# A change to a kernel

A Trainium2 kernel in raw Bass. Each change is traced through the code before it is run; then its result is given, and at the end why.

## The inputs

From the reference program:

~~~python
kernel_name = 'mk_perceiver_d4_seqx_r8_930c6c'
~~~

The reference program's inputs, by name, type and shape:

~~~text
x: float32 [32, 32, 128]
ctx_1024: float32 [32, 257, 128]
mask_SxS2_bk0: bool [32, 257]
L0_xattn_Wq_w: float32 [128, 128]
L0_xattn_Wq_b: float32 [128]
L0_xattn_Wkv_w: float32 [8, 128, 32]
L0_xattn_Wkv_b: float32 [8, 32]
L0_xattn_Wo_w: float32 [128, 128]
L0_xattn_Wo_b: float32 [128]
L0_attn_qkv_w: float32 [128, 384]
L0_attn_qkv_b: float32 [384]
L0_attn_out_w: float32 [128, 128]
L0_attn_out_b: float32 [128]
L0_ffn_rhs: float32 [128, 128]
L1_xattn_Wq: float32 [128, 128]
L1_xattn_Wkv: float32 [128, 256]
L1_attn_Wqk: float32 [128, 128]
L1_attn_bqk: float32 [128]
L1_attn_gamma: float32 [2, 128]
L1_attn_beta: float32 [2, 128]
L1_attn_Wv: float32 [128, 128]
L1_attn_bv: float32 [128]
L1_attn_rel_emb: float32 [32, 1]
L1_ffn_ln1_w: float32 [128]
L1_ffn_ln1_b: float32 [128]
L1_ffn_q_w: float32 [128, 128]
L1_ffn_q_b: float32 [128]
L1_ffn_k_w: float32 [128, 128]
L1_ffn_k_b: float32 [128]
L1_ffn_v_w: float32 [128, 128]
L1_ffn_v_b: float32 [128]
L1_ffn_o_w: float32 [128, 128]
L1_ffn_o_b: float32 [128]
L1_ffn_ln2_w: float32 [128]
L1_ffn_ln2_b: float32 [128]
L1_ffn_router_w: float32 [128, 16]
L1_ffn_fc1_w: float32 [16, 128, 512]
L1_ffn_fc1_b: float32 [16, 512]
L1_ffn_fc2_w: float32 [16, 512, 128]
L1_ffn_fc2_b: float32 [16, 128]
L2_xattn_W_ih: float32 [512, 256]
L2_xattn_W_hh: float32 [512, 128]
L2_xattn_b_ih: float32 [512]
L2_xattn_b_hh: float32 [512]
L2_xattn_Wq: float32 [128, 128]
L2_xattn_Wout: float32 [128, 256]
L2_xattn_b_out: float32 [128]
L2_attn_W_kv_down: float32 [128, 128]
L2_attn_W_k_up: float32 [128, 128]
L2_attn_W_v_up: float32 [128, 128]
L2_attn_W_q: float32 [128, 128]
L2_attn_W_q_rope: float32 [128, 32]
L2_attn_W_k_rope: float32 [128, 32]
L2_attn_W_o: float32 [128, 128]
L2_ffn_wq: float32 [128, 128]
L2_ffn_bq: float32 [128]
L2_ffn_wk: float32 [128, 128]
L2_ffn_bk: float32 [128]
L2_ffn_wv: float32 [128, 128]
L2_ffn_bv: float32 [128]
L2_ffn_wo: float32 [128, 128]
L2_ffn_bo: float32 [128]
L2_ffn_ln1_g: float32 [128]
L2_ffn_ln1_b: float32 [128]
L2_ffn_ln2_g: float32 [128]
L2_ffn_ln2_b: float32 [128]
L2_ffn_wr: float32 [128, 8]
L2_ffn_w1: float32 [8, 128, 512]
L2_ffn_b1: float32 [8, 512]
L2_ffn_w2: float32 [8, 512, 128]
L2_ffn_b2: float32 [8, 128]
L3_xattn_Wq: float32 [128, 128]
L3_xattn_bq: float32 [128]
L3_xattn_Wk: float32 [128, 128]
L3_xattn_bk: float32 [128]
L3_xattn_Wv: float32 [128, 128]
L3_xattn_bv: float32 [128]
L3_attn_Wq: float32 [128, 128]
L3_attn_Wk: float32 [128, 128]
L3_attn_Wv: float32 [128, 128]
L3_attn_Wo: float32 [128, 128]
L3_ffn_gate: float32 [128, 8]
L3_ffn_W1: float32 [8, 128, 256]
L3_ffn_b1: float32 [8, 256]
L3_ffn_W2: float32 [8, 256, 128]
L3_ffn_b2: float32 [8, 128]
~~~

## The kernel

This version passes the check below. Parts that the changes do not touch are left out, as marked.

~~~python
from contextlib import ExitStack
import numpy as np
import concourse.bass as bass
from concourse import mybir
F32 = mybir.dt.float32
BF16 = mybir.dt.bfloat16
ALU = mybir.AluOpType
ACT = mybir.ActivationFunctionType
AX = mybir.AxisListType
P = 128
D = 128
BATCH = 32
SEQ = 32
KEYS = 257
# ... lines 15 to 17 left out
BANK = 512
GROUP = BANK // P
GROUPS = TILES // GROUP
KCH = 86
# ... lines 22 to 30 left out
FIRST = 1
# ... lines 32 to 40 left out
        rows = 4 * dk
# ... lines 42 to 54 left out
    inv = (1.0 / 10000.0 ** (np.arange(0, 32, 2, dtype=np.float32) / 32)).astype(np.float32)
# ... lines 56 to 58 left out
    inv = (10000.0 ** (-np.arange(0, 8, 2, dtype=np.float32) / 8)).astype(np.float32)
# ... lines 60 to 142 left out
    rows = np.zeros((BATCH, 3 * KCH, D), np.float32)
    rows[:, :KEYS] = ctx
    return rows.reshape(BATCH, 3, KCH, D).transpose(2, 0, 1, 3)
class Env:
    def __init__(self, nc, stack):
        self.nc, self.stack, self.n, self.next_sem = nc, stack, 0, FIRST_SEM
    def sb(self, stack, name, shape, dt=F32):
        self.n += 1
        return stack.enter_context(self.nc.sbuf_tensor(f"{name}_{self.n}", shape, dt))
    def sem(self, stack, name):
        self.n += 1
        self.next_sem += 1
        return stack.enter_context(self.nc.semaphore(f"{name}_{self.n}", num=self.next_sem - 1))
# ... lines 156 to 162 left out
    def w(self, name):
        a, b = self.wcols[name]
        return self.W[:, a:b]
# ... lines 166 to 168 left out
    def bank(self, b, n=BANK):
        return self.PS[:, b, 0:n]
def head_start(env, semaphores):
    with env.nc.Block() as block:
        @block.sync
        def _(sp):
            for sem in semaphores:
                sp.sem_inc(sem, FIRST)
def keep_busy(env, n, bank=7):
    for _ in range(n):
        env.nc.tensor.matmul(env.bank(bank), env.c("ident"), env.C[:, 0:BANK], start=True, stop=True)
# ... lines 180 to 182 left out
def over(ap, axis, shape):
    return ap.unsqueeze(axis).broadcast_to(shape)
def norm_transpose(env, src, turned, keep=None, scale=None, shift=None, onward=None):
# ... lines 186 to 232 left out
                                        env.c("ident")).then_inc(tile_turned, 1)
# ... lines 234 to 253 left out
def self_attention(env, layer, R, qsrc, kvsrc, scale, causal=False, biases=True, rope=None, qk_rope=False):
# ... lines 255 to 258 left out
    spread, ident = env.c("spread8"), env.c("ident")
    PS = env.PS
    SCORES, TURNED, SUMS = ((0, 1), (2, 3)), (4, 5), (6, 7)
    UNITS = 2 * GROUPS
# ... lines 263 to 270 left out
        top = env.sb(s, "top", [P, UNITS, 2, GROUP, 4])
        inv = env.sb(s, "inv", [P, UNITS, 32])
# ... lines 273 to 286 left out
        S = {n: env.sem(s, n) for n in names}
# ... lines 288 to 359 left out
                def weigh(u):
                    g, half = u // 2, u % 2
                    if u == 0:
                        pe.wait_ge(S["act_values"], 1)
                        pe.wait_ge(S["dve_values"], 1)
                        pe.wait_ge(S["keys_ready"], 2)
                        pe.wait_ge(S["q_ready"], 2)
                    if u >= 2:
                        pe.wait_ge(S["att_ready"], u - 1)
                    for c in range(2):
                        pe.wait_ge(S["probsT_ready"], 2 * u + c + 1)
                        for t in range(GROUP):
                            at = (t * 2 + c) * 4 * E1
                            for b in range(PER_TILE):
                                last = nc.tensor.matmul(PS[32 * b:32 * b + 32, SUMS[half], at:at + 4 * E1],
                                                        probsT[:, u, c * GROUP + t, 32 * b:32 * b + 32],
                                                        v[:, b, g * GROUP + t, 2 * half + c, :, :], start=True, stop=True)
                    last.then_inc(S["weighed"], 1)
# ... lines 378 to 456 left out
                def exp(u):
                    act.wait_ge(S["shifted"], u + 1)
                    nc.scalar.activation(sc[:, u, :, :, :, :], sc[:, u, :, :, :, :], ACT.Exp, scale=scale
                                         ).then_inc(S["exped"], 1)
                def turned(u):
                    for c in range(2):
                        act.wait_ge(S["turned"], 2 * u + c + 1)
                        nc.scalar.copy(probsT[:, u, c * GROUP:(c + 1) * GROUP, :],
                                       PS[:, TURNED[c], :].rearrange("p (t r) -> p t r", t=GROUP)
                                       ).then_inc(S["probsT_ready"], 1)
# ... lines 467 to 548 left out
                    nc.vector.tensor_tensor(R[:, :, :], R[:, :, :], over(w("ob"), 1, [P, TILES, D]), ALU.add)
# ... lines 550 to 576 left out
def cross_attention(env, layer, X, ctxT, qT, dk, scale, biases):
    nc = env.nc
    env.stage()
    rows = 4 * dk
# ... lines 581 to 583 left out
    spread, own, fold, ident = env.c(f"spread{dk}"), env.c(f"own_head{dk}"), env.c("fold"), env.c("ident")
    PS = env.PS
    PADDED = 3 * KCH
    bank_of = lambda k, i: 4 * (k % 2) + i
    SUMS, INV, KEY, VALUE = 0, 1, 2, 3
# ... lines 589 to 593 left out
        probs = [env.sb(s, f"probs{y}", [P, n_c, PADDED]) for y in range(2)]
        probsT = [env.sb(s, f"probsT{y}", [KCH, n_c, 3, P]) for y in range(2)]
        ntop = [env.sb(s, f"minus_top{y}", [P, n_c]) for y in range(2)]
        total = [env.sb(s, f"total{y}", [P, n_c]) for y in range(2)]
        inv = [env.sb(s, f"inv{y}", [P, n_c]) for y in range(2)]
# ... lines 599 to 606 left out
        S = {n: env.sem(s, n) for n in names}
# ... lines 608 to 660 left out
                def weigh(k):
                    pe.wait_ge(S["dve_probsT"], (k + 1) * (n_c - 1))
                    pe.wait_ge(S["act_probsT"], k + 1)
                    for i in range(3):
                        for c in range(n_c):
                            last = nc.tensor.matmul(PS[row(c), bank_of(k, SUMS), 0:P], v[k % 2][:, i, row(c)],
                                                    probsT[k % 2][:, c, i, :], start=i == 0, stop=i == 2)
                    last.then_inc(S["weighed"], 1)
                    pe.wait_ge(S["inv_ready"], k + 1)
                    for c in range(n_c):
                        last = nc.tensor.matmul(PS[row(c), bank_of(k, INV), 0:SEQ], inv_own[k % 2][:, c, :], fold,
                                                start=True, stop=True)
                    last.then_inc(S["inv_turned"], 1)
# ... lines 674 to 702 left out
                def exp(k):
                    for c in range(n_c):
                        act.wait_ge(S["top_ready"], k * (n_c // 2) + c // 2 + 1)
                        nc.scalar.activation(probs[k % 2][:, c, 0:KEYS], PS[:, bank_of(k, c), 0:KEYS], ACT.Exp,
                                             bias=ntop[k % 2][:, c:c + 1], accum_out=total[k % 2][:, c:c + 1]
                                             ).then_inc(S["exped"], 1)
# ... lines 709 to 732 left out
                def turned(k, c):
                    dve.wait_ge(S["turned"], k * n_c + c + 1)
                    nc.vector.tensor_copy(probsT[k % 2][:, c, :, :],
                                          PS[0:KCH, bank_of(k, c), 0:3 * P].rearrange("p (i r) -> p i r", r=P)
                                          ).then_inc(S["dve_probsT"], 1)
# ... lines 738 to 766 left out
                    nc.vector.tensor_tensor(X[:, :, :], X[:, :, :], over(w("ob"), 1, [P, TILES, D]), ALU.add)
# ... lines 768 to 782 left out
def single_cross_attention(env, layer, X, ctxT, ctx_rows, rows_loaded, qT, mask, scale):
# ... lines 784 to 786 left out
    ident = env.c("ident")
    PS = env.PS
    SCORES, TURNED, SUMS, BACK, OUT = (0, 1), (2, 3), (4, 5), 6, 7
    Q, QB = (2, 3), 4
    PADDED = 3 * KCH
    with ExitStack() as s:
# ... lines 793 to 795 left out
        probs = [env.sb(s, f"probs{y}", [P, PADDED]) for y in range(2)]
        probsT = [env.sb(s, f"probsT{y}", [KCH, 3, P]) for y in range(2)]
        ntop = env.sb(s, "minus_top", [P, TILES])
        total = env.sb(s, "total", [P, TILES])
        inv = env.sb(s, "inv", [P, TILES])
        cx = [env.sb(s, f"ctx_sum{y}", [P, D]) for y in range(2)]
# ... lines 802 to 804 left out
        S = {n: env.sem(s, n) for n in names}
        with nc.Block() as block:
# ... lines 807 to 828 left out
                def weigh(t):
                    pe.wait_ge(S["probsT_ready"], t + 1)
                    if t == 0:
                        pe.wait_ge(S["qb_ready"], 1)
                        pe.wait_ge(rows_loaded, LOADED)
                    if t >= 2:
                        pe.wait_ge(S["cx_ready"], t - 1)
                    for i in range(3):
                        for j in range(PER_TILE):
                            r = slice(32 * j, 32 * j + 32)
                            last = nc.tensor.matmul(PS[r, SUMS[t % 2], 0:D], probsT[t % 2][:, i, r],
                                                    ctx_rows[:, t * PER_TILE + j, i, :], start=i == 0, stop=i == 2)
                    last.then_inc(S["weighed"], 1)
# ... lines 842 to 874 left out
                def exp(t):
                    act.wait_ge(S["top_ready"], t + 1)
                    if t >= 2:
                        act.wait_ge(S["turned"], t - 1)
                    nc.scalar.activation(probs[t % 2][:, :], sc[t % 2][:, :], ACT.Exp, bias=ntop[:, t:t + 1],
                                         accum_out=total[:, t:t + 1]).then_inc(S["exped"], 1)
# ... lines 881 to 903 left out
            def _(dve):
                def top(t):
                    dve.wait_ge(S["scored"], t + 1)
                    if t >= 2:
                        dve.wait_ge(S["exped"], t - 1)
                    nc.vector.scalar_tensor_tensor(sc[t % 2][:, 0:KEYS], PS[:, SCORES[t % 2], 0:KEYS], qb[:, t:t + 1],
                                                   mask[:, :], ALU.add, ALU.add).then_inc(S["biased"], 1)
                    dve.drain()
                    nc.vector.tensor_reduce(ntop[:, t:t + 1], sc[t % 2][:, 0:KEYS], AX.X, ALU.max, negate=True
                                            ).then_inc(S["top_ready"], 1)
                def turned(t):
                    dve.wait_ge(S["turned"], t + 1)
                    if t >= 2:
                        dve.wait_ge(S["weighed"], t - 1)
                    nc.vector.tensor_copy(probsT[t % 2][:, :, :],
                                          PS[0:KCH, TURNED[t % 2], 0:3 * P].rearrange("p (i r) -> p i r", r=P)
                                          ).then_inc(S["probsT_ready"], 1)
                    nc.vector.reciprocal(inv[:, t:t + 1], total[:, t:t + 1])
# ... lines 922 to 940 left out
def int8_matmul(env, X, z):
    nc = env.nc
    env.stage()
    PS = env.PS
    WT = env.w("L0f_T")
    ident = env.c("ident")
# ... lines 947 to 958 left out
        S = {n: env.sem(s, n) for n in names}
# ... lines 960 to 1017 left out
def laplacian_attention(env, X, zT, bias_in, bias_placed):
    nc = env.nc
    env.stage()
    PS = env.PS
    mu, std = float(np.sqrt(0.5)), float(np.sqrt(0.25 * np.pi))
    w = lambda n: env.w("L1a_" + n)
    SCORES, OUT = 4, (6, 7)
    blocks = [P, TILES, SEQ]
    with ExitStack() as s:
        bias = env.sb(s, "bias", [P, SEQ])
# ... lines 1028 to 1034 left out
        inv = env.sb(s, "inverse", blocks)
        cum = env.sb(s, "gelu", blocks)
        weights = env.sb(s, "weights_by_tile", [P, TILES, PER_TILE, SEQ])
        names = ("qk_projected", "qk_swished", "qk_ready", "v_projected", "v_biased", "v_ready", "scored", "sim_ready",
                 "gelu_ready", "weights_ready", "weighed")
        S = {n: env.sem(s, n) for n in names}
# ... lines 1041 to 1112 left out
def route(env, gates, gatesT, zT, router, n_experts, capacity, floor, factor, places=None):
    nc = env.nc
    env.stage()
    PS = env.PS
# ... lines 1117 to 1122 left out
        pr = env.sb(s, "probs", full)
# ... lines 1124 to 1126 left out
        S = {n: env.sem(s, n) for n in names}
# ... lines 1128 to 1220 left out
def experts(env, acc, zT, gates, gatesT, dram, b2, n_experts, hidden, func):
    nc = env.nc
    env.stage()
    PS = env.PS
    n_f = hidden // P
    cols = hidden + n_f * D + n_f
    units = 2 * n_f
    with ExitStack() as s:
# ... lines 1229 to 1232 left out
        S = {n: env.sem(s, n) for n in names}
        loaded = [env.sem(s, f"expert_loaded{i}") for i in range(2)]
        head_start(env, [S[n] for n in ("fc2_done", "hidden_ready", "added")])
        with nc.Block() as block:
# ... lines 1237 to 1245 left out
            def _(pe):
# ... lines 1247 to 1252 left out
                with pe.Fori(0, n_experts // 2) as i:
                    for x in range(2):
# ... lines 1255 to 1267 left out
                        for t in range(TILES):
# ... lines 1269 to 1272 left out
                            else:
                                pe.wait_ge(S["added"], FIRST + e * TILES)
# ... lines 1275 to 1280 left out
            def _(act):
                with act.Fori(0, n_experts // 2) as i:
                    for x in range(2):
                        e = i * 2 + x
                        act.wait_ge(loaded[x], i * 16 + 16)
                        act.wait_ge(S["fc2_done"], FIRST + i * 2 * TILES)
                        for u in range(units):
                            half, f = u // n_f, u % n_f
                            act.wait_ge(S["fc1_done"], e * units + u + 1)
                            nc.scalar.activation(h[x][:, f, half * BANK:(half + 1) * BANK], PS[:, u % 4, :], func,
                                                 bias=wt[x][:, hidden + n_f * D + f:hidden + n_f * D + f + 1]
                                                 ).then_inc(S["hidden_ready"], 1)
            @block.gpsimd
            def _(pool):
                with pool.Fori(0, n_experts // 2) as i:
                    for x in range(2):
                        pool.wait_ge(S["added"], FIRST + i * 2 * TILES)
# ... lines 1298 to 1300 left out
            def _(dve):
# ... lines 1302 to 1305 left out
                with dve.Fori(0, n_experts // 2) as i:
                    for x in range(2):
                        e = i * 2 + x
                        dve.wait_ge(S["gate_copied"], e + 1)
                        for t in range(TILES):
                            dve.wait_ge(S["fc2_done"], FIRST + e * TILES + t + 1)
# ... lines 1312 to 1314 left out
def dispatched_experts(env, acc, z, scale, shift, gates, gatesT, places, dram, b2, n_experts, hidden, func):
    nc = env.nc
    env.stage()
    PS = env.PS
    n_f = hidden // P
    cols = hidden + n_f * D + n_f
    XIN, Y, HIDDEN, BACK, OUT = 0, 1, 2, (3, 4), (5, 6)
    half_tiles = TILES // 2
    with ExitStack() as s:
# ... lines 1324 to 1327 left out
        h = env.sb(s, "hidden", [P, n_f, P])
# ... lines 1329 to 1333 left out
        S = {n: env.sem(s, n) for n in names}
        loaded = [env.sem(s, f"expert_loaded{i}") for i in range(2)]
        head_start(env, [S[n] for n in ("gated", "added")])
# ... lines 1337 to 1342 left out
        with nc.Block() as block:
# ... lines 1344 to 1352 left out
            def _(pe):
# ... lines 1354 to 1359 left out
                def turn(x):
                    for t in range(TILES):
                        last = nc.tensor.transpose(PS[:, BACK[t // half_tiles], t % half_tiles * P:(t % half_tiles + 1) * P],
                                                   slot_of[x][:, t, :], env.c("ident"))
                        if t % half_tiles == half_tiles - 1:
                            last.then_inc(S["turned"], 1)
# ... lines 1366 to 1372 left out
                def step(pair, e, x, after):
# ... lines 1374 to 1386 left out
                    pe.wait_ge(S["gated"], FIRST + e * 2)
# ... lines 1388 to 1403 left out
            def _(act):
                def arrive(e, x):
# ... lines 1406 to 1408 left out
                    act.wait_ge(S["turned"], e * 2 + 1)
                    nc.scalar.copy(slot_ofT[x][:, 0:BANK], env.bank(BACK[0])).then_inc(S["first_turned_copied"], 1)
                    act.wait_ge(S["fc1_done"], e + 1)
                    for f in range(n_f):
                        at = hidden + n_f * D + f
                        last = nc.scalar.activation(h[:, f, :], PS[:, HIDDEN, f * P:(f + 1) * P], func,
                                                    bias=wt[x][:, at:at + 1])
# ... lines 1416 to 1423 left out
            def _(dve):
                def know_slots(e, x):
                    mine = places[:, :, bass.ds(e, 1)] if not isinstance(e, int) else places[:, :, e:e + 1]
# ... lines 1427 to 1429 left out
                def second_back(e, x):
                    dve.wait_ge(S["turned"], e * 2 + 2)
                    nc.vector.tensor_copy(slot_ofT[x][:, BANK:2 * BANK], env.bank(BACK[1])
                                          ).then_inc(S["second_turned_copied"], 1)
                def step(pair, e, x, after):
# ... lines 1435 to 1440 left out
                    for half in range(2):
# ... lines 1442 to 1444 left out
                        dve.wait_ge(S["added"], FIRST + e * 2)
                        nc.vector.tensor_tensor(gated[half][:, :, :], env.bank(OUT[half]).rearrange("p (t d) -> p t d", d=D),
                                                gate.broadcast_to([P, half_tiles, D]), ALU.mult).then_inc(S["gated"], 1)
# ... lines 1448 to 1456 left out
            def _(pool):
                def step(pair, e, x, after):
                    for half in range(2):
                        mine = acc[:, half * half_tiles:(half + 1) * half_tiles, :]
                        pool.wait_ge(S["gated"], FIRST + e * 2 + half + 1)
                        nc.gpsimd.tensor_tensor(mine, mine, gated[half][:, :, :], ALU.add).then_inc(S["added"], 1)
# ... lines 1463 to 1468 left out
            for o in others:
                nc.vector.tensor_tensor(X[:, :, :], X[:, :, :], o[:, :, :], ALU.add)
                dve.drain()
def context_lstm(env, X, zT, ctxT):
    nc = env.nc
    env.stage()
    PS = env.PS
    w = lambda n: env.w("L2x_" + n)
# ... lines 1477 to 1519 stand in the diff
                nc.vector.tensor_scalar(w_h[:, 0:3 * P], w("hh")[:, 0:3 * P], 0.25, None, ALU.mult)
                nc.vector.tensor_scalar(w_h[:, 3 * P:4 * P], w("hh")[:, 3 * P:4 * P], 0.5, None, ALU.mult)
                nc.vector.tensor_scalar(w_a[:, 0:3 * P], w("iha")[:, 0:3 * P], 0.5, None, ALU.mult)
                nc.vector.tensor_copy(w_a[:, 3 * P:4 * P], w("iha")[:, 3 * P:4 * P])
                nc.vector.tensor_scalar(w_o[:, :], w("oh"), 0.5, None, ALU.mult)
# ... lines 1525 to 1540 stand in the diff
                    dve.wait_ge(S["rows_done"], n + 1)
# ... lines 1542 to 1548 stand in the diff
                    for b in (2 * n, 2 * n + 1):
                        if b >= 3:
                            pe.wait_ge(S["keys_ready"], b - 2)
                        nc.tensor.matmul(PS[:, b % 3, 0:KEYS], w("q"), ctxT[:, b, :], start=True, stop=True
                                         ).then_inc(S["keys_done"], 1)
                    if n >= 2:
                        pe.wait_ge(S["rows_ready"], n)
                    for x in range(4):
                        last = nc.tensor.matmul(PS[:, 6 + n % 2, x * D:(x + 1) * D],
# ... lines 1558 to 1566 stand in the diff
                    for half in range(2):
                        n = 2 * i + half
                        if n >= 3:
                            pe.wait_ge(S["gx_ready"], n - 2)
                        nc.tensor.matmul(PS[:, n % 3, :], w("ihx")[:, i * P:(i + 1) * P],
                                         zT[:, half * BANK:(half + 1) * BANK], start=True, stop=True
                                         ).then_inc(S["gx_done"], 1)
            @block.scalar
            def _(act):
                for b in range(BATCH):
                    act.wait_ge(S["keys_done"], b + 1)
                    nc.scalar.activation(keysT[:, b, :], PS[:, b % 3, 0:KEYS], ACT.Copy, scale=0.5
                                         ).then_inc(S["keys_ready"], 1)
                act.wait_ge(S["weights_ready"], 1)
                for i in range(4):
                    for half in range(2):
                        n = 2 * i + half
                        b = slice(half * BATCH // 2, (half + 1) * BATCH // 2)
                        act.wait_ge(S["gx_done"], n + 1)
                        nc.scalar.activation(gx[:, 0:SEQ, i, b].rearrange("p t b -> p b t"),
# ... lines 1587 to 1592 stand in the diff
                def by_columns(bank, cols, lhsT, rhs, start, stop):
                    for c in range(4):
# ... lines 1595 to 1743 stand in the diff
                flat = outs[:, :, :].rearrange("p b t -> p (b t)")
                for t in range(TILES):
                    last = nc.tensor.transpose(PS[:, 6 + t // 4, (t % 4) * P:(t % 4 + 1) * P],
                                               flat[:, t * P:(t + 1) * P], ident)
                last.then_inc(S["outs_turned"], 1)
            @block.vector
            def _(dve):
# ... lines 1751 to 1753 left out
def perceiver(nc, dram, wcols, ccols, x_in, out):
    with ExitStack() as top:
        env = Env(nc, top)
        env.wcols, env.ccols = wcols, ccols
        env.W = env.sb(top, "weights", [P, dram["weights"].shape[1]])
        env.C = env.sb(top, "constants", [P, dram["constants"].shape[1]])
        env.PS = top.enter_context(nc.psum_tensor("banks", [P, 8, BANK], F32))
        X = env.sb(top, "X", [P, TILES, D])
        zT = env.sb(top, "zT", [P, TOKENS])
        ctx_flat = env.sb(top, "ctxT", [P, BATCH * KEYS + 1])
        ctxT = ctx_flat[:, 0:BATCH * KEYS].rearrange("p (b k) -> p b k", k=KEYS)
        mask_in = env.sb(top, "mask_words", [P, KEYS, 2], mybir.dt.int32)
        mask = env.sb(top, "mask", [P, KEYS])
        env.same_place = env.sb(top, "same_place", [P, P], BF16)
        env.later = env.sb(top, "later_masked", [P, SEQ], BF16)
        env.v_own = env.sb(top, "v_own", [P, PER_TILE, TILES, 4, 4, E1])
# ... lines 1770 to 1774 left out
        x_loaded, ctx_loaded, rest_loaded, rows_loaded, buckets_loaded, bias_summed, bias_copied, \
            bias_stored, bias_placed, stored = (
            top.enter_context(nc.semaphore(n))
            for n in ("x_loaded", "ctx_loaded", "rest_loaded", "rows_loaded", "buckets_loaded", "bias_summed",
                      "bias_copied", "bias_stored", "bias_placed", "stored"))
        with nc.Block() as block:
            @block.sync
            def _(sp):
# ... lines 1783 to 1785 left out
                sp.dma_start(env.W[:, 0:first], dram["weights"][:, 0:first]).then_inc(x_loaded, 16)
                sp.dma_start(ctxT, dram["ctxT"]).then_inc(ctx_loaded, 16)
                sp.dma_start(env.W[:, first:], dram["weights"][:, first:]).then_inc(rest_loaded, 16)
# ... lines 1789 to 1852 left out
        def mixture(layer, n, hidden, capacity, func, scale, causal):
            eps = float(np.finfo(np.float32).eps)
            with ExitStack() as s:
                Y = env.sb(s, "Y", [P, TILES, D])
                acc = env.sb(s, "acc", [P, TILES, D])
                gates = env.sb(s, "gates", [P, TILES, n])
# ... lines 1859 to 1892 left out
        def level3():
            norm_transpose(env, X, zT)
            self_attention(env, "L3a_", X, zT, zT, 8 ** -0.5, causal=True, biases=False, rope="pair")
            with ExitStack() as s:
                acc = env.sb(s, "acc", [P, TILES, D])
                gates = env.sb(s, "gates", [P, TILES, 8])
# ... lines 1899 to 1910 left out
def kernel(**inputs):
# ... lines 1912 to 1914 left out
    weights, tables = packed_weights(inputs), constants()
# ... lines 1916 to 1920 left out
        return where, np.concatenate(list(parts.values()), axis=1)
    wcols, weights = columns(weights)
    ccols, tables = columns(tables)
    ctx = np.asarray(inputs["ctx_1024"])
    ctxT, ctx_rows = ctx.transpose(2, 0, 1), chunked_rows(ctx)
# ... lines 1926 to 1940 left out
~~~

## The check

Each version is built for the chip and then run in the instruction-level simulator with its race detector on. The run must end, and the outputs must be finite and agree with the reference within bounds. A version can fail by a data race, a semaphore race, a deadlock, NaN or inf, wrong values, a read of memory that it has not written, or a refusal by the build. The simulator fills memory that was never written with NaN and refuses most reads of bytes that still belong to an earlier tile.

## Change 1, to the kernel above

~~~diff
--- before.py
+++ after.py
@@ -1477,43 +1477,42 @@
     ident = env.c("ident")
     own_row = env.c("own_row").rearrange("p (i m) -> p i m", i=8)
     batch_of_row = env.c("batch_of_row")
-    GATES, CTX, OUT = (0, 7), 5, 6
-    TURNED, SCORES = (1, 2), (3, 4)
-    HALF = 4
+    GATES, CTX, SCORES, OUT, TURNED = (0, 7), (5, 1), (3, 4), 6, 2
+    HALF, OWN = 4, BATCH // 2
     with ExitStack() as s:
         keysT = env.sb(s, "scored_ctxT", [P, BATCH, KEYS])
         rows = env.sb(s, "projected_ctx", [P, BATCH, 2, D])
-        lastrow = env.sb(s, "projected_ctx_last", [P, D])
-        gx = env.sb(s, "gates_of_x", [P, SEQ + 1, 4, BATCH])
+        lastrow = [env.sb(s, f"projected_ctx_last{x}", [P, D]) for x in range(2)]
+        gx = env.sb(s, "gates_of_x", [P, SEQ, 4, BATCH])
         w_a = env.sb(s, "w_attn", [P, 4 * P])
         w_h = env.sb(s, "w_hidden", [P, 4 * P])
         w_o = env.sb(s, "w_out_hidden", [P, P])
         gb = env.sb(s, "gate_bias", [P, 4])
         outs = env.sb(s, "outs", [P, BATCH, SEQ])
-        attn = env.sb(s, "attn", [P, BATCH])
-        h2 = env.sb(s, "h2", [P, BATCH])
-        c2 = env.sb(s, "c2", [P, BATCH])
-        gt = env.sb(s, "gates_tanh", [P, 4, BATCH])
-        u = env.sb(s, "in_part", [P, BATCH])
-        f = env.sb(s, "kept_part", [P, BATCH])
-        tc = env.sb(s, "tanh_c", [P, BATCH])
-        gate_spread = env.sb(s, "out_gate_spread", [P, 4, 8, 8])
-        hbd = env.sb(s, "h_spread", [P, 4, 8, 8])
+        outs_by_half = outs[:, :, :].rearrange("p (j x i) t -> p j x i t", x=2, i=HALF)
+        h2 = [env.sb(s, f"h2{x}", [P, OWN]) for x in range(2)]
+        c2 = [env.sb(s, f"c2{x}", [P, OWN]) for x in range(2)]
+        gt = [env.sb(s, f"gates_tanh{x}", [P, 4, OWN]) for x in range(2)]
+        u = [env.sb(s, f"in_part{x}", [P, OWN]) for x in range(2)]
+        f = [env.sb(s, f"kept_part{x}", [P, OWN]) for x in range(2)]
+        tc = [env.sb(s, f"tanh_c{x}", [P, OWN]) for x in range(2)]
+        gate_spread = [env.sb(s, f"out_gate_spread{x}", [P, 4, HALF, HALF]) for x in range(2)]
+        hbd = [env.sb(s, f"h_spread{x}", [P, 4, HALF, HALF]) for x in range(2)]
         ntop = [env.sb(s, f"minus_top{x}", [P, 1]) for x in range(2)]
         total = [env.sb(s, f"total{x}", [P, 1]) for x in range(2)]
         inv = [env.sb(s, f"inv{x}", [P, 1]) for x in range(2)]
         probs = [env.sb(s, f"probs{x}", [P, KEYS]) for x in range(2)]
-        pT = [env.sb(s, f"probsT_spread{x}", [P, 2, 4, HALF, 8]) for x in range(2)]
-        share = env.sb(s, "inv_of_row", [P, 4, 8])
-        in_half = [env.sb(s, f"row_in_half{x}", [P, 1]) for x in range(2)]
-        last_prob = [env.sb(s, f"last_prob{x}", [P, 1]) for x in range(2)]
-        cx = env.sb(s, "ctx_sum", [P, D])
+        pT = [env.sb(s, f"probsT_spread{x}", [P, 2, 4, HALF, HALF]) for x in range(2)]
+        share = [env.sb(s, f"inv_of_row{x}", [P, 4, HALF]) for x in range(2)]
+        cx = [env.sb(s, f"ctx_sum{x}", [P, D]) for x in range(2)]
+        turner = env.sb(s, "turner", [P, 4, HALF, HALF])
+        mine = env.sb(s, "own_column", [P, 4, HALF, HALF])
+        row_of = batch_of_row.rearrange("p (j i) -> p j i", i=8)[:, :, 0:HALF]
         names = ("weights_ready", "gx_done", "gx_ready", "keys_done", "keys_ready", "rows_done", "rows_ready",
                  "gates_done", "tanh_ready", "c_ready", "tanh_c_ready", "h_ready", "h_spread", "scored",
                  "top_ready", "exped", "turned", "pT_ready", "summed", "cx_ready",
                  "out_done", "attn_ready", "outs_turned")
         S = {n: env.sem(s, n) for n in names}
-        head_start(env, [S["attn_ready"]])
         with nc.Block() as block:
             @block.vector
             def _(dve):
@@ -1525,16 +1524,16 @@
                 nc.vector.tensor_tensor(gb[:, :], w("bih"), w("bhh"), ALU.add)
                 dve.drain()
                 nc.vector.tensor_scalar(gb[:, 0:3], gb[:, 0:3], 0.5, None, ALU.mult).then_inc(S["weights_ready"], 1)
+                nc.vector.tensor_copy(mine[:, :, :, :], over(own_row[:, 0:HALF, 0:HALF], 1, [P, 4, HALF, HALF]))
+                dve.drain()
+                nc.vector.tensor_tensor(turner[:, :, :, :], row_of.unsqueeze(3).broadcast_to([P, 4, HALF, HALF]),
+                                        mine[:, :, :, :], ALU.mult)
                 for x in range(2):
-                    of_half = batch_of_row.rearrange("p (j i) -> p j i", i=8)[:, :, HALF * x:HALF * (x + 1)]
-                    nc.vector.tensor_reduce(in_half[x][:, :], of_half, AX.XY, ALU.add)
-                nc.vector.memset(attn[:, :], 0.0)
-                nc.vector.memset(h2[:, :], 0.0)
-                nc.vector.memset(c2[:, :], 0.0)
-                nc.vector.memset(gx[:, SEQ, :, :], 0.0)
+                    nc.vector.memset(h2[x][:, :], 0.0)
+                    nc.vector.memset(c2[x][:, :], 0.0)
                 nc.vector.memset(PS[:, SCORES[0], :], 0.0)
                 nc.vector.memset(PS[:, SCORES[1], :], 0.0)
-                nc.vector.memset(PS[:, CTX, :], 0.0)
+                nc.vector.memset(PS[:, CTX[0], :], 0.0)
                 dve.drain()
                 dve.sem_inc(S["rows_ready"], 1)
                 for n in range(BATCH // 2):
@@ -1542,7 +1541,8 @@
                     nc.vector.tensor_copy(rows[:, 2 * n:2 * n + 2, :, :].rearrange("p b c d -> p (b c d)"),
                                           PS[:, 6 + n % 2, :]).then_inc(S["rows_ready"], 1)
                 dve.wait_ge(S["rows_done"], BATCH // 2 + 1)
-                nc.vector.tensor_copy(lastrow[:, :], PS[:, CTX, 0:D])
+                for x in range(2):
+                    nc.vector.tensor_copy(lastrow[x][:, :], PS[:, CTX[0], x * D:(x + 1) * D])
             @block.tensor
             def _(pe):
                 for n in range(BATCH // 2):
@@ -1558,9 +1558,11 @@
                                                 ctxT[:, 2 * n + x // 2, x % 2 * P:(x % 2 + 1) * P], w("oc"),
                                                 start=True, stop=True)
                     last.then_inc(S["rows_done"], 1)
-                for j in range(4):
-                    last = nc.tensor.matmul(PS[32 * j:32 * j + 8, CTX, 0:D], ctxT[:, 8 * j:8 * j + 8, KEYS - 1],
-                                            w("oc"), start=True, stop=True)
+                for x in range(2):
+                    for j in range(4):
+                        b = 8 * j + HALF * x
+                        last = nc.tensor.matmul(PS[32 * j:32 * j + HALF, CTX[0], x * D:(x + 1) * D],
+                                                ctxT[:, b:b + HALF, KEYS - 1], w("oc"), start=True, stop=True)
                 last.then_inc(S["rows_done"], 1)
                 pe.wait_ge(S["keys_ready"], BATCH)
                 for i in range(4):
@@ -1587,6 +1589,8 @@
                                              PS[:, n % 3, :].rearrange("p (b t) -> p b t", t=SEQ), ACT.Identity,
                                              bias=gb[:, i:i + 1], scale=0.5 if i < 3 else 1.0
                                              ).then_inc(S["gx_ready"], 1)
+        def nth(t, x):
+            return 2 * t + x + 1
         with nc.Block() as block:
             @block.tensor
             def _(pe):
@@ -1595,149 +1599,168 @@
                         r = slice(32 * c, 32 * c + 32)
                         last = nc.tensor.matmul(PS[r, bank, cols], lhsT[:, r], rhs, start=start, stop=stop)
                     return last
-                def gates_of_x(t, bank):
-                    nc.tensor.matmul(PS[:, bank, 0:4 * BATCH], ident,
-                                     gx[:, bass.ds(t, 1), :, :].rearrange("p o g b -> p (o g b)"),
-                                     start=True, stop=False)
-                def gates_of(weights, state, i, bank, last=False):
-                    return by_columns(bank, slice(i * BATCH, (i + 1) * BATCH), weights[:, i * P:(i + 1) * P],
-                                      state[:, :], False, last)
+                def gates_of(weights, state, x, stop):
+                    for i in range(4):
+                        last = by_columns(GATES[x], slice(i * OWN, (i + 1) * OWN), weights[:, i * P:(i + 1) * P], state,
+                                          False, stop and i == 3)
+                    return last
+                def gates_of_x(t, x):
+                    of_step = gx[:, t, :, :].rearrange("p g (j x i) -> p g j x i", x=2, i=HALF)[:, :, :, x, :]
+                    nc.tensor.matmul(PS[:, GATES[x], 0:4 * OWN], ident, of_step, start=True, stop=False)
+                def of_hidden(t, x):
+                    pe.wait_ge(S["h_ready"], nth(t, x))
+                    by_columns(OUT, slice(x * OWN, (x + 1) * OWN), w_o[:, :], h2[x][:, :], True, False)
+                    if t + 1 < SEQ:
+                        gates_of_x(t + 1, x)
+                        gates_of(w_h, h2[x][:, :], x, False)
+                def out(t, x):
+                    pe.wait_ge(S["cx_ready"], nth(t, x))
+                    by_columns(OUT, slice(x * OWN, (x + 1) * OWN), cx[x][:, :],
+                               share[x][:, :, :].rearrange("p j i -> p (j i)"), False, True
+                               ).then_inc(S["out_done"], 1)
+                def gates_of_attn(t, x):
+                    pe.wait_ge(S["attn_ready"], nth(t - 1, x))
+                    if t < SEQ:
+                        gates_of(w_a, outs_by_half[:, :, x, :, t - 1], x, True).then_inc(S["gates_done"], 1)
                 def score(x, i):
                     for j in range(4):
-                        last = nc.tensor.matmul(PS[32 * j:32 * j + 8, SCORES[x], 0:KEYS], hbd[:, j, HALF * x + i, :],
+                        last = nc.tensor.matmul(PS[32 * j:32 * j + HALF, SCORES[x], 0:KEYS], hbd[x][:, j, i, :],
                                                 keysT[:, 8 * j + HALF * x + i, :], start=i == 0, stop=i == HALF - 1)
                     return last
-                def turn_probs(x):
+                def turn_probs(t, x):
+                    pe.wait_ge(S["exped"], nth(t, x))
                     for c in range(2):
-                        last = nc.tensor.transpose(PS[:, TURNED[x], c * P:(c + 1) * P],
-                                                   probs[x][:, c * P:(c + 1) * P], ident)
+                        last = nc.tensor.matmul(PS[:, TURNED, c * 4 * OWN:(c + 1) * 4 * OWN],
+                                                probs[x][:, c * P:(c + 1) * P],
+                                                turner[:, :, :, :].rearrange("p j i m -> p (j i m)"), start=True, stop=True)
+                    last.then_inc(S["turned"], 1)
+                def weigh(x, n):
+                    c, i = n // HALF, n % HALF
+                    for j in range(4):
+                        last = nc.tensor.matmul(PS[32 * j:32 * j + HALF, CTX[x], 0:D], pT[x][:, c, j, i, :],
+                                                rows[:, 8 * j + HALF * x + i, c, :], start=n == 0, stop=n == 2 * HALF - 1)
                     return last
-                def weigh(x, c, i):
-                    for j in range(4):
-                        last = nc.tensor.matmul(PS[32 * j:32 * j + 8, CTX, 0:D], pT[x][:, c, j, i, :],
-                                                rows[:, 8 * j + HALF * x + i, c, :],
-                                                start=x + i + c == 0, stop=x * c * i == HALF - 1)
-                    return last
-                gates_of_x(0, GATES[0])
-                for i in range(4):
-                    gates_of(w_h, h2, i, GATES[0])
-                for t, (now, then) in enumerate((GATES, GATES[::-1]) * (SEQ // 2)):
-                    pe.wait_ge(S["attn_ready"], FIRST + t)
-                    for i in range(4):
-                        last = gates_of(w_a, attn, i, now, last=i == 3)
-                    last.then_inc(S["gates_done"], 1)
-                    gates_of_x(t + 1, then)
-                    nc.tensor.matmul(PS[:, TURNED[0], :], ident, zT[:, 0:BANK],
-                                     start=True, stop=True)
-                    pe.wait_ge(S["h_spread"], t * 2 + 1)
+                for x in range(2):
+                    gates_of_x(0, x)
+                    gates_of(w_h, h2[x][:, :], x, True).then_inc(S["gates_done"], 1)
+                for t in range(SEQ):
+                    pe.wait_ge(S["h_spread"], nth(t, 0))
                     for i in range(HALF):
                         last = score(0, i)
                     last.then_inc(S["scored"], 1)
-                    pe.wait_ge(S["h_spread"], t * 2 + 2)
+                    pe.wait_ge(S["h_spread"], nth(t, 1))
                     for i in range(HALF - 1):
                         score(1, i)
-                    pe.wait_ge(S["exped"], t * 2 + 1)
-                    turn_probs(0).then_inc(S["turned"], 1)
+                    turn_probs(t, 0)
                     score(1, HALF - 1).then_inc(S["scored"], 1)
-                    pe.wait_ge(S["pT_ready"], t * 4 + 1)
-                    for i in range(HALF):
-                        weigh(0, 0, i)
-                    pe.wait_ge(S["pT_ready"], t * 4 + 2)
-                    for i in range(HALF // 2):
-                        weigh(0, 1, i)
-                    pe.wait_ge(S["exped"], t * 2 + 2)
-                    turn_probs(1).then_inc(S["turned"], 1)
-                    for i in range(HALF // 2, HALF):
-                        weigh(0, 1, i)
-                    for c in range(2):
-                        pe.wait_ge(S["pT_ready"], t * 4 + 2 + c + 1)
-                        for i in range(HALF):
-                            last = weigh(1, c, i)
+                    of_hidden(t, 0)
+                    pe.wait_ge(S["pT_ready"], nth(t, 0))
+                    for n in range(5):
+                        weigh(0, n)
+                    turn_probs(t, 1)
+                    for n in range(5, 2 * HALF):
+                        last = weigh(0, n)
                     last.then_inc(S["summed"], 1)
-                    pe.wait_ge(S["h_ready"], t + 1)
-                    by_columns(OUT, slice(0, BATCH), w_o[:, :], h2[:, :], True, False)
-                    gates_of(w_h, h2, 0, then)
-                    pe.wait_ge(S["cx_ready"], t + 1)
-                    by_columns(OUT, slice(0, BATCH), cx[:, :], share[:, :, :].rearrange("p j i -> p (j i)"),
-                               False, True).then_inc(S["out_done"], 1)
-                    for i in range(1, 4):
-                        gates_of(w_h, h2, i, then)
-                nc.tensor.matmul(PS[:, GATES[0], 0:1], ident, gx[:, SEQ, 0, 0:1], start=False, stop=True)
+                    pe.wait_ge(S["pT_ready"], nth(t, 1))
+                    for n in range(4):
+                        weigh(1, n)
+                    out(t, 0)
+                    for n in range(4, 7):
+                        weigh(1, n)
+                    gates_of_attn(t + 1, 0)
+                    weigh(1, 7).then_inc(S["summed"], 1)
+                    of_hidden(t, 1)
+                    out(t, 1)
+                    nc.tensor.matmul(PS[:, TURNED, 0:2 * P], ident, zT[:, 0:2 * P], start=True, stop=True)
+                    gates_of_attn(t + 1, 1)
             @block.scalar
             def _(act):
-                for t, now in enumerate(GATES * (SEQ // 2)):
-                    act.wait_ge(S["gates_done"], t + 1)
-                    nc.scalar.activation(gt[:, :, :].rearrange("p g b -> p (g b)"), PS[:, now, 0:4 * BATCH], ACT.Tanh
-                                         ).then_inc(S["tanh_ready"], 1)
-                    act.wait_ge(S["c_ready"], t + 1)
-                    nc.scalar.activation(tc[:, :], c2[:, :], ACT.Tanh, scale=0.5).then_inc(S["tanh_c_ready"], 1)
-                    for x in range(2):
-                        act.wait_ge(S["top_ready"], t * 2 + x + 1)
-                        nc.scalar.activation(probs[x][:, :], PS[:, SCORES[x], 0:KEYS], ACT.Exp, bias=ntop[x][:, :],
-                                             accum_out=total[x][:, :]).then_inc(S["exped"], 1)
-                    act.wait_ge(S["out_done"], t + 1)
-                    nc.scalar.activation(attn[:, :], PS[:, OUT, 0:BATCH], ACT.Tanh, bias=w("ob")
+                def gates(t, x):
+                    if t < SEQ:
+                        act.wait_ge(S["gates_done"], nth(t, x))
+                        nc.scalar.activation(gt[x][:, :, :].rearrange("p g b -> p (g b)"), PS[:, GATES[x], 0:4 * OWN],
+                                             ACT.Tanh).then_inc(S["tanh_ready"], 1)
+                def cell(t, x):
+                    if t < SEQ:
+                        act.wait_ge(S["c_ready"], nth(t, x))
+                        nc.scalar.activation(tc[x][:, :], c2[x][:, :], ACT.Tanh, scale=0.5).then_inc(S["tanh_c_ready"], 1)
+                def exp(t, x):
+                    act.wait_ge(S["top_ready"], nth(t, x))
+                    nc.scalar.activation(probs[x][:, :], PS[:, SCORES[x], 0:KEYS], ACT.Exp, bias=ntop[x][:, :],
+                                         accum_out=total[x][:, :]).then_inc(S["exped"], 1)
+                def out(t, x):
+                    act.wait_ge(S["out_done"], nth(t, x))
+                    nc.scalar.activation(outs_by_half[:, :, x, :, t], PS[:, OUT, x * OWN:(x + 1) * OWN]
+                                         .rearrange("p (j i) -> p j i", i=HALF), ACT.Tanh, bias=w("ob")
                                          ).then_inc(S["attn_ready"], 1)
-                    act.drain()
-                    nc.scalar.copy(outs[:, :, bass.ds(t, 1)].rearrange("p b o -> p (b o)"), attn[:, :])
+                gates(0, 0)
+                cell(0, 0)
+                gates(0, 1)
+                cell(0, 1)
+                for t in range(SEQ):
+                    exp(t, 0)
+                    exp(t, 1)
+                    out(t, 0)
+                    gates(t + 1, 0)
+                    cell(t + 1, 0)
+                    out(t, 1)
+                    gates(t + 1, 1)
+                    cell(t + 1, 1)
             @block.vector
             def _(dve):
-                def by_row(values):
-                    return values.rearrange("p (j i) -> p j i", i=8)
-                def spread_probs(x, c):
-                    cols = PS[:, TURNED[x], c * P:(c + 1) * P].rearrange("p (j i) -> p j i", i=32)
-                    mine = own_row[:, HALF * x:HALF * (x + 1), :]
-                    return nc.vector.tensor_tensor(pT[x][:, c, :, :, :], cols[:, :, HALF * x:HALF * (x + 1)]
-                                                   .unsqueeze(3).broadcast_to([P, 4, HALF, 8]),
-                                                   over(mine, 1, [P, 4, HALF, 8]), ALU.mult)
-                def top(x):
-                    return nc.vector.tensor_reduce(ntop[x][:, :], PS[:, SCORES[x], 0:KEYS], AX.X, ALU.max, negate=True)
-                def shares(dve, x):
+                def cell(t, x):
+                    if t < SEQ:
+                        dve.wait_ge(S["tanh_ready"], nth(t, x))
+                        nc.vector.scalar_tensor_tensor(u[x][:, :], gt[x][:, 0, :], 1.0, gt[x][:, 3, :], ALU.add, ALU.mult)
+                        nc.vector.scalar_tensor_tensor(f[x][:, :], gt[x][:, 1, :], 1.0, c2[x][:, :], ALU.add, ALU.mult)
+                        dve.drain()
+                        nc.vector.scalar_tensor_tensor(c2[x][:, :], f[x][:, :], 0.5, u[x][:, :], ALU.mult, ALU.add
+                                                       ).then_inc(S["c_ready"], 1)
+                        nc.vector.scalar_tensor_tensor(gate_spread[x][:, :, :, :].rearrange("p j i m -> p (j i) m"),
+                                                       gt[x][:, 2, :].unsqueeze(2).broadcast_to([P, OWN, HALF]), 1.0,
+                                                       mine[:, :, :, :].rearrange("p j i m -> p (j i) m"),
+                                                       ALU.add, ALU.mult)
+                def hidden(t, x):
+                    if t < SEQ:
+                        dve.drain()
+                        dve.wait_ge(S["tanh_c_ready"], nth(t, x))
+                        nc.vector.tensor_tensor(hbd[x][:, :, :, :], gate_spread[x][:, :, :, :],
+                                                tc[x][:, :].rearrange("p (j i) -> p j i", i=HALF).unsqueeze(3)
+                                                .broadcast_to([P, 4, HALF, HALF]), ALU.mult).then_inc(S["h_spread"], 1)
+                        nc.vector.scalar_tensor_tensor(h2[x][:, :], gt[x][:, 2, :], 1.0, tc[x][:, :], ALU.add, ALU.mult
+                                                       ).then_inc(S["h_ready"], 1)
+                def top(t, x):
+                    dve.wait_ge(S["scored"], nth(t, x))
+                    nc.vector.tensor_reduce(ntop[x][:, :], PS[:, SCORES[x], 0:KEYS], AX.X, ALU.max, negate=True
+                                            ).then_inc(S["top_ready"], 1)
+                def turned(t, x):
+                    dve.wait_ge(S["turned"], nth(t, x))
+                    nc.vector.tensor_copy(pT[x][:, :, :, :, :].rearrange("p c j i m -> p (c j i m)"),
+                                          PS[:, TURNED, 0:8 * OWN]).then_inc(S["pT_ready"], 1)
+                def shares(x):
                     nc.vector.reciprocal(inv[x][:, :], total[x][:, :])
                     dve.drain()
-                    i = slice(HALF * x, HALF * (x + 1))
-                    of_row = batch_of_row.rearrange("p (j i) -> p j i", i=8)[:, :, i]
-                    nc.vector.tensor_scalar(share[:, :, i], of_row, inv[x][:, :], None, ALU.mult)
+                    nc.vector.tensor_scalar(share[x][:, :, :], row_of, inv[x][:, :], None, ALU.mult)
+                def ctx_sum(t, x):
+                    dve.wait_ge(S["summed"], nth(t, x))
+                    nc.vector.scalar_tensor_tensor(cx[x][:, :], lastrow[x][:, :], probs[x][:, KEYS - 1:KEYS],
+                                                   PS[:, CTX[x], 0:D], ALU.mult, ALU.add).then_inc(S["cx_ready"], 1)
+                nc.vector.memset(PS[:, CTX[1], :], 0.0)
+                cell(0, 0)
+                hidden(0, 0)
                 for t in range(SEQ):
-                    dve.wait_ge(S["tanh_ready"], t + 1)
-                    nc.vector.scalar_tensor_tensor(u[:, :], gt[:, 0, :], 1.0, gt[:, 3, :], ALU.add, ALU.mult)
-                    nc.vector.scalar_tensor_tensor(f[:, :], gt[:, 1, :], 1.0, c2[:, :], ALU.add, ALU.mult)
-                    dve.drain()
-                    nc.vector.scalar_tensor_tensor(c2[:, :], f[:, :], 0.5, u[:, :], ALU.mult, ALU.add
-                                                   ).then_inc(S["c_ready"], 1)
-                    nc.vector.scalar_tensor_tensor(gate_spread[:, :, :, :], by_row(gt[:, 2, :]).unsqueeze(3)
-                                                   .broadcast_to([P, 4, 8, 8]), 1.0,
-                                                   over(own_row, 1, [P, 4, 8, 8]), ALU.add, ALU.mult)
-                    dve.drain()
-                    dve.wait_ge(S["tanh_c_ready"], t + 1)
-                    for x in range(2):
-                        i = slice(HALF * x, HALF * (x + 1))
-                        nc.vector.tensor_tensor(hbd[:, :, i, :], gate_spread[:, :, i, :],
-                                                by_row(tc[:, :])[:, :, i].unsqueeze(3)
-                                                .broadcast_to([P, 4, HALF, 8]), ALU.mult
-                                                ).then_inc(S["h_spread"], 1)
-                    nc.vector.scalar_tensor_tensor(h2[:, :], gt[:, 2, :], 1.0, tc[:, :], ALU.add, ALU.mult
-                                                   ).then_inc(S["h_ready"], 1)
-                    dve.wait_ge(S["scored"], t * 2 + 1)
-                    top(0).then_inc(S["top_ready"], 1)
-                    dve.wait_ge(S["turned"], t * 2 + 1)
-                    for c in range(2):
-                        spread_probs(0, c).then_inc(S["pT_ready"], 1)
-                    dve.wait_ge(S["scored"], t * 2 + 2)
-                    top(1).then_inc(S["top_ready"], 1)
-                    shares(dve, 0)
-                    nc.vector.tensor_tensor(last_prob[0][:, :], probs[0][:, KEYS - 1:KEYS], in_half[0][:, :],
-                                            ALU.mult)
-                    dve.wait_ge(S["turned"], t * 2 + 2)
-                    for c in range(2):
-                        spread_probs(1, c).then_inc(S["pT_ready"], 1)
-                    shares(dve, 1)
-                    nc.vector.scalar_tensor_tensor(last_prob[1][:, :], probs[1][:, KEYS - 1:KEYS], in_half[1][:, :],
-                                                   last_prob[0][:, :], ALU.mult, ALU.add)
-                    dve.drain()
-                    dve.wait_ge(S["summed"], t + 1)
-                    nc.vector.scalar_tensor_tensor(cx[:, :], lastrow[:, :], last_prob[1][:, :], PS[:, CTX, 0:D],
-                                                   ALU.mult, ALU.add).then_inc(S["cx_ready"], 1)
+                    cell(t, 1)
+                    hidden(t, 1)
+                    top(t, 0)
+                    turned(t, 0)
+                    top(t, 1)
+                    shares(0)
+                    turned(t, 1)
+                    shares(1)
+                    ctx_sum(t, 0)
+                    cell(t + 1, 0)
+                    ctx_sum(t, 1)
+                    hidden(t + 1, 0)
         with nc.Block() as block:
             @block.tensor
             def _(pe):
~~~

### Trace

1. The hunks, in order.
 - Constants: GATES (0,7), CTX (5,1), SCORES (3,4), OUT 6, TURNED 2, OWN 16. Most buffers become pairs indexed x. `turner` and `mine` are new. `attn`, `in_half`, `last_prob` and the `head_start` on `attn_ready` are gone, and gx loses its row SEQ.
 - First block, vector: fills `mine` and `turner`, zeroes h2/c2 pairs and banks 3, 4, 5, and copies `lastrow[x]`.
 - First block, tensor: eight M=4 matmuls into bank 5, columns x*D.
 - `nth(t, x) = 2t+x+1`.
 - Second block: the three engines are rewritten for two half batches.

2. Are `mine` and `turner` right and written in time? `mine[p,j,i,m]` is own_row[i,m] for i,m<4. A `dve.drain()` stands before the multiply that reads it, and both are next used after the block ends. `turner` = row_of[p,j,i]·own[i,m]. Rows sit at 32j+i in the old outputs `PS[32*j:32*j+8,...]`, and `row_of` keeps i<4, matching the new `32*j:32*j+HALF`. Every operand has at most three free dims, as the removed `spread_probs` had.

3. lastrow: batch 8j+4x+m lands at partition 32j+m, columns x*D. Does the bank 5 memset precede it? The PE waited `rows_ready` up to 15, and the first count comes after the memsets and a drain. `rows_done` reaches 16+1=17, the value DVE awaits. Both groups start and stop at once, so cleared bits lose nothing. Unwritten rows are zeros.

4. Semaphore order. Each name is raised by one engine. gates_done: (0,0)=1, (0,1)=2, then gates_of_attn(1,0)=3, (1,1)=4, up to 64. c_ready and h_spread on DVE: (0,0), then (0,1) inside t=0, (1,0) at its end. attn_ready: 1,2,...,64, with no FIRST offset now in either wait or increment. All agree with nth, so no wait can be met by a different increment.

5. First trip for deadlock.
 - PE raises gates_done 1, 2. ACT gates(0,0), DVE cell(0,0), ACT cell(0,0), DVE hidden(0,0) follow; likewise for x=1.
 - PE scores x=0 (scored 1), DVE top, ACT exp. PE runs three scores of x=1, turn_probs(0,0), the last score (scored 2), and of_hidden(0,0) on h_ready 1.
 - DVE turned(0,0) gives pT_ready 1, then top(0,1). PE weighs 0..4, turns x=1 after exped 2, finishes with summed 1.
 - DVE shares(0), turned(0,1), shares(1), ctx_sum(0,0) give cx_ready 1. PE out(0,0), ACT out, attn_ready 1, gates_done 3.
 - Could DVE cell(1,0), placed before ctx_sum(0,1), block? It wants tanh_ready 3. ACT gates(1,0) needs gates_done 3, which the PE raises before it needs cx_ready 2. ACT cell(1,0) needs c_ready 3, already issued by DVE ahead of ctx_sum(0,1). Then PE weigh(1,7) gives summed 2, cx_ready 2, out_done 2, attn_ready 2, gates_done 4. The cycle does not close.
 - ACT cell(1,1) wants c_ready 4 from DVE cell(1,1), after hidden(1,0), which needs only tanh_c 3.

6. Middle trip t=15 repeats this with offset 30. Last trip t=31: `t < SEQ` skips gates, cell and hidden of 32. gates_of_attn(32,x) still waits for attn_ready 63 and 64, which ACT out(31,x) gives. No wait is left over.

7. Single bank 2 for both halves: can turn_probs(t,1) overwrite what DVE reads? It follows `pe.wait_ge(S["pT_ready"], nth(t, 0))`, raised by the copy itself. The filler of 256 columns follows the nth(t,1) wait. The next turn overwrites it on the PE in program order.

8. Bank 6 shared by both halves. of_hidden(t,0) opens with start=True and out(t,0) closes it; nothing else writes bank 6 between. of_hidden(t,1) clears the bank's bits only after gates_of_attn(t+1,0) waited for attn_ready(t,0), so the ACT read is over and no partial sum is open. Per the Trainium skill's PSUM page a second start clears only bits, not data. of_hidden(t+1,0) follows the wait on attn_ready(t,1).

9. Banks 0 and 7. gates_of_x(t+1,x) covers 128 partitions × 64 columns with start=True, so later start=False matmuls add. It comes after h_ready(t,x), which implies ACT's read of that bank. Banks 3, 4: rewritten after exped(t,x). Banks 5, 1: weigh(t+1,x) comes after pT_ready(t+1,x), behind ctx_sum(t,x) on DVE. Bank 1 is zeroed in the second block: could PE weigh(1,0) run before the memset ends? It awaits pT_ready 2, and cell(0,0)'s drain lies between. PE and ACT do not touch bank 1 before that.

10. SBUF reuse. gt[x]: ACT gates(t+1,x) follows gates_done(t+1,x), behind PE's h_ready(t,x), raised by gt's last reader. tc[x]: cell(t+1,x) on ACT follows c_ready, preceded by DVE's drain. probs[x]: exp(t+1,x) follows top_ready(t+1,x), behind ctx_sum(t,x) and hidden's drain. At t=30 into 31 that drain is still present. h2[x] and hbd[x]: rewritten after tanh_c(t+1,x), behind all PE reads.

11. share[1] at t=31: written, then two ctx_sum instructions with no drain before cx_ready 64. Is the PE's read ordered? VectorE is strict FIFO in the skill's queue text, and the increment fires at completion of a later instruction in that FIFO. In earlier trips cell's drain stands between. total[0] is read after turned(t,0), so after exped; inv has its drain.

12. Values. turn_probs yields probs[32j+i, key]·δ(i,m) in 64 columns per c; 2·64 = 128 = 8·OWN = the size of pT. Idle probs rows are exp(0)=1 times zero. weigh picks rows of batch 8j+4x+i, as score picks keys. gates columns are g·16+j·4+i, matching gt. outs_by_half maps b=8j+4x+i; its [P,4,4] moving view onto 16 columns resembles the kept `v[:, b, ..., :, :]` operand. At t=0 the attention term is absent, equal to the old zero attn.

13. RAW in cell: u and f are drained before c2; gate_spread is drained by hidden. Space shrinks (gx loses 512 bytes per partition, gate_spread and pT get smaller).

14. No fault was found. The riskiest new access is turn_probs(t,1) into the single bank 2, closed by the PE's wait on pT_ready nth(t,0); next is share[1] on the last trip, resting on VectorE's FIFO. The forecast is that the version passes.

Verdict before the run: it passes the check (chance of passing: 88 in 100).

### Result

The version passed the check. It also gave the right result on a Trainium2 chip.

## Why change 1 passed

A near version failed with a data race:

~~~text
PsumBankConflict: PSUM bank conflict (core 0): PE WRITE(banks) and the earlier Activation READ(banks) both use PSUM bank 6, partitions 0-31, and nothing orders them: the earlier instruction is Activation instruction #797 and engine PE is only synchronized with Activation instructions through #796.
Prior Instruction I-14518 : ACT Activation wait:S[out_done_416]>=63 out=[dt.float32@outs_363_set+31:[[1024, 128], [256, 4], [32, 4]]] in=[dt.float32@banks_set+3072:[[4096, 128], [1, 16]], dt.float32@weights_1_set+5826:[[8261, 128], [1, 1]], 1, 0] func=ActivationFunctionType.Tanh  update:S[attn_ready_417]++1
[cut]
~~~

From that version to this one:

~~~diff
--- before.py
+++ after.py
@@ -1620,6 +1620,6 @@
                                ).then_inc(S["out_done"], 1)
                 def gates_of_attn(t, x):
+                    pe.wait_ge(S["attn_ready"], nth(t - 1, x))
                     if t < SEQ:
-                        pe.wait_ge(S["attn_ready"], nth(t - 1, x))
                         gates_of(w_a, outs_by_half[:, :, x, :, t - 1], x, True).then_inc(S["gates_done"], 1)
                 def score(x, i):
~~~

The tightest place is PSUM bank 6, which both half batches now share. `of_hidden(t, 1)` writes columns 16 to 31 with start=True, soon after ScalarE's `out(t, 0)` reads columns 0 to 15. Disjoint columns do not help. The PSUM skill page makes the bank × quadrant the unit of collision, and the message reports the bank and "partitions 0-31".

The order comes from `gates_of_attn(t + 1, 0)`, which the PE issues before `of_hidden(t, 1)`. Its `pe.wait_ge(S["attn_ready"], nth(t - 1, x))` stands outside `if t < SEQ`. At t=31 it therefore still waits for 63, although no gates of step 32 are computed.

The near version had that wait inside the `if`, so both calls for step 32 waited for nothing. Its message names the Activation with `out_done` >= 63, which writes `outs` at +31 and reads `banks` at +3072 = 6·512, 16 columns. That is `out(31, 0)`. The printed text does not name the PE writer; it is likely `of_hidden(31, 1)`, the next PE write to bank 6. Earlier trips had the wait in both versions.

The old loop had one OUT group a step, with `pe.wait_ge(S["attn_ready"], FIRST + t)` before the next.

The trace in hindsight. Steps 6 and 8 decided it. Step 6 saw that `gates_of_attn(32,x)` still waits for 63 and 64, and step 8 that this wait orders the ACT read of bank 6 before `of_hidden(t,1)`. Recounted, nth(31, 0) = 63 and nth(31, 1) = 64. The last step ranked bank 2 and `share[1]` as riskier than bank 6, where the near version broke. The `share[1]` doubt of step 11, with two `ctx_sum` calls and no drain at t=31, is settled for the checker by the pass, and the chip run gave the right result. Steps 2 and 12 took the contents of `own_row` and `batch_of_row` from how the old code used them, since the tables are built in left-out lines.

To carry over. When two halves share a PSUM bank, check on the last trip too that the wait ordering one half's read before the other half's write is still executed, even where the work it guards is skipped by an `if`.
